# A change to a kernel

A Trainium2 kernel in raw Bass. Each change is traced through the code before it is run; then its result is given, and at the end why.

## The kernel

This version passes the check below. Parts that the changes do not touch are left out, as marked.

~~~python
import numpy as np
import concourse.bass as bass
import concourse.mybir as mybir
from concourse.alu_op_type import AluOpType as ALU
F32 = mybir.dt.float32
F32R = mybir.dt.float32r
BF16 = mybir.dt.bfloat16
ACT = mybir.ActivationFunctionType
AX = mybir.AxisListType
P = 128
TOK = 512
D = 512
KT = D // P
HEADS = 16
DH = D // HEADS
HPG = P // DH
CTX = 8192
CHUNK = 512
CHUNKS = CTX // CHUNK
GL = HEADS // HPG // 2
# ... lines 21 to 24 left out
def f32(ap):
    return ap.bitcast(F32)
def split_product(pe, out, w_hi, w_lo, x_hi, x_lo, steps=KT, start=True, stop=True):
    n = 0
    for k in range(steps):
        for w, x in ((w_hi, x_hi), (w_lo, x_hi), (w_hi, x_lo)):
            ins = pe.matmul(out, w(k), x(k), start=start and n == 0, stop=stop and n == 3 * steps - 1)
            n += 1
    return ins
# ... lines 34 to 61 left out
    def sb(self, name, shape, dtype):
        return self.stack.enter_context(self.nc.sbuf_tensor(f"{self.tag}_{name}", shape, dtype))
    def psum(self, name, shape):
        return self.stack.enter_context(self.nc.psum_tensor(f"{self.tag}_{name}", shape, F32))
    def sem(self, name):
        self.sems.append(self.nc.alloc_semaphore(name=f"{self.tag}_{name}"))
        return self.sems[-1]
# ... lines 69 to 72 left out
def after(eng, done):
    for sem, count in done:
        eng.wait_ge(sem, count)
def normalise(nc, dve, act_done, s, x, normed, stats, n_done):
# ... lines 77 to 83 left out
    dve.tensor_scalar(root[:, 0, :], mv[:, :, 1], EPS, None, ALU.add).then_inc(n_done, 1)
# ... lines 85 to 87 left out
    for t in range(KT):
        dve.tensor_scalar(normed[:, t, :], x[:, t, :], mv[:, t, 0:1], root[:, 2, t:t + 1],
                          ALU.subtract, ALU.mult).then_inc(n_done, 1)
# ... lines 91 to 93 left out
HALF_TILES = KT // 2
QUADS = HEADS // HPG * KT
PAIRS = 2 * QUADS
MX_SLOTS = 3
HALF = CHUNK // 2
RING, NKV, NPROBS = 6, 4, 2
# ... lines 100 to 105 stand in the diff
    own = [(c, g, t) for g in (0, 1) for t in range(KT)] if c < CHUNKS else []
    return before, own
def quad_number(c, g, t):
    return QUADS * c + KT * g + t
class Queries:
# ... lines 111 to 118 stand in the diff
    ident, ident_made, Q = keep["ident"], keep["ident_made"], keep["queries"]
    qs, mxc, bank = Q.qs, Q.mxc, Q.bank
    with ExitStack() as stack:
        s = Scope(nc, stack, "cm", keep["stages"])
        wk = [s.sb(f"wk{i}", [P, KT, D], F32R) for i in range(2)]
        wv = [s.sb(f"wv{i}", [P, KT, D], F32R) for i in range(2)]
        q_hi = s.sb("q_hi", [P, KT, TOK], F32R)
        ctx_raw = s.sb("ctx_raw", [P, 2, HALF_TILES, CHUNK], F32)
        ctx, k_cut, v = [None, None], [None, None], [None, None]
        def room(i):
            ctx[i] = [s.sb(f"ctx{i}{p}", [P, KT, CHUNK], F32R) for p in range(2)]
            k_cut[i] = [s.sb(f"k_cut{i}{p}", [P, KT, CHUNK + (1 - p) * HALF], F32R) for p in range(2)]
# ... lines 131 to 133 left out
        ctx_in, cut_hi, cut_lo = [s.sem(f"ctx_in{i}") for i in range(2)], s.sem("cut_hi"), s.sem("cut_lo")
        normed_n, rooted, turned = s.sem("normed_n"), s.sem("rooted"), s.sem("turned")
        wq_hi, wq_lo, wk_hi, wk_lo, wv_hi, wv_lo = (s.sem(f"w{n}_{p}") for n in "qkv" for p in ("hi", "lo"))
        xt_hi, xt_lo, q_full, q_hi_n, q_lo_n, stacked = (s.sem("xt_hi"), s.sem("xt_lo"), s.sem("q_full"), s.sem("q_hi_n"),
# ... lines 138 to 145 stand in the diff
            x = p.sb("x", [P, KT, D], F32)
            raw = [p.sb(f"raw{i}", [P, KT, D], F32) for i in range(2)]
            wq = [p.sb(f"wq{i}", [P, KT, D], F32R) for i in range(2)]
            stats = p.sb("st", [P, KT, 6], F32), p.sb("mv", [P, KT, 2], F32), p.sb("root", [P, 3, KT], F32)
# ... lines 150 to 152 left out
            def _(sp):
                sp.dma_start(x[:], rows(I["x"])).then_inc(x_in, 16)
                sp.dma_start(raw[0][:], rows(I["L0_xattn_W_q"])).then_inc(wq_in, 16)
                sp.dma_start(raw[1][:], rows(I["L0_xattn_W_k"])).then_inc(wk_in, 16)
                for piece in range(2):
                    sp.dma_start(ctx_raw[:, piece], rows(I["ctxT"])[:, HALF_TILES * piece:HALF_TILES * (piece + 1), 0:CHUNK]).then_inc(ctx_in[piece], 16)
                sp.wait_ge(wq_lo, KT)
                sp.dma_start(raw[0][:], rows(I["L0_xattn_W_v"])).then_inc(wv_in, 16)
                sp.wait_ge(q_lo_n, KT)
                for j in range(HPG):
                    for b, part in enumerate((q_hi, q_hi, q_lo)):
                        sp.dma_start(f32(qs[DH * b:DH * b + DH, :, j, :]), f32(part[DH * j:DH * j + DH, :, :])).then_inc(stacked, 16)
            @block.scalar
            def _(act):
# ... lines 167 to 175 left out
                for k in range(KT):
                    nc.scalar.copy(wk[0][:, k, :], raw[1][:, k, :]).then_inc(wk_hi, 1)
                for k in range(KT):
                    act.wait_ge(ctx_in[k // HALF_TILES], 16)
                    nc.scalar.copy(ctx[0][0][:, k, :], ctx_raw[:, k // HALF_TILES, k % HALF_TILES, :]).then_inc(cut_hi, 1)
# ... lines 181 to 183 left out
                for k in range(KT):
                    nc.scalar.copy(wv[0][:, k, :], raw[0][:, k, :]).then_inc(wv_hi, 1)
            @block.gpsimd
            def _(pool):
                for k in range(KT):
                    pool.wait_ge(wk_hi, k + 1)
                    nc.gpsimd.tensor_tensor(wk[1][:, k, :], raw[1][:, k, :], f32(wk[0][:, k, :]), ALU.subtract).then_inc(wk_lo, 1)
                for k in range(KT):
                    pool.wait_ge(cut_hi, k + 1)
                    nc.gpsimd.tensor_tensor(ctx[0][1][:, k, :], ctx_raw[:, k // HALF_TILES, k % HALF_TILES, :], f32(ctx[0][0][:, k, :]),
                                            ALU.subtract).then_inc(cut_lo, 1)
                for k in range(KT):
                    pool.wait_ge(wv_hi, k + 1)
                    nc.gpsimd.tensor_tensor(wv[1][:, k, :], raw[0][:, k, :], f32(wv[0][:, k, :]), ALU.subtract).then_inc(wv_lo, 1)
            @block.vector
            def _(dve):
                dve.wait_ge(x_in, 16)
                normalise(nc, nc.vector, rooted, p, x, x, stats, normed_n)
                for k in range(KT):
                    dve.wait_ge(wq_hi, k + 1)
                    nc.vector.tensor_tensor(wq[1][:, k, :], raw[0][:, k, :], f32(wq[0][:, k, :]), ALU.subtract).then_inc(wq_lo, 1)
                for k in range(KT):
                    dve.wait_ge(xt_hi, k + 1)
                    nc.vector.tensor_tensor(xt[1][:, k, :], bank[:, 4 + k, :], f32(xt[0][:, k, :]), ALU.subtract).then_inc(xt_lo, 1)
                for k in range(KT):
                    dve.wait_ge(q_hi_n, k + 1)
                    nc.vector.tensor_tensor(q_lo[:, k, :], bank[:, k, :], f32(q_hi[:, k, :]), ALU.subtract).then_inc(q_lo_n, 1)
            @block.tensor
            def _(pe):
# ... lines 213 to 220 left out
                for m in range(KT):
                    cols = slice(P * m, P * m + P)
                    split_product(nc.tensor, bank[:, m, :], lambda k: wq[0][:, k, cols], lambda k: wq[1][:, k, cols],
                                  lambda k: xt[0][:, k, :], lambda k: xt[1][:, k, :]).then_inc(q_full, 1)
# ... lines 225 to 243 stand in the diff
        def _(act):
            def excess(quads):
                for quad in quads:
                    for h in range(2):
                        n = 2 * quad_number(*quad) + h
                        b = 2 * (n % MX_SLOTS)
                        act.wait_ge(max_full, n + 1)
                        nc.scalar.activation(above[n % MX_SLOTS][:], bank[:, b:b + 2, HALF:], ACT.Relu).then_inc(max_cut, 1)
            for c in range(CHUNKS + 1):
# ... lines 253 to 267 stand in the diff
                    excess(own[2 * t:2 * t + 1])
                    act.wait_ge(v_full, KT * c + t + 1)
                    if c >= 2 and t == 0:
                        act.wait_ge(v_stored[c % 2], 16 * (c // 2))
                    nc.scalar.copy(v[c % 2][:, :, t, :], bank[:, 6 + t % 2, :].rearrange("p (g d) -> p g d", g=KT)).then_inc(v_n, 1)
                    excess(own[2 * t + 1:2 * t + 2])
        @block.gpsimd
        def _(pool):
# ... lines 276 to 292 stand in the diff
                for h in range(2):
                    n = 2 * quad_number(c, g, t) + h
                    b = 2 * (n % MX_SLOTS)
                    dve.wait_ge(max_cut, n + 1)
                    for j in range(2):
                        head, rest = HPG * g + 2 * h + j, above[n % MX_SLOTS][:, j, :]
                        nc.vector.tensor_tensor_reduce(out=rest, in0=bank[:, b + j, 0:HALF], in1=rest,
                                                       scale=1.0, scalar=-FAR, op0=ALU.add, op1=ALU.max,
                                                       accum_out=mxc[:, t, head, c:c + 1]).then_inc(max_read, 1)
            for c in range(CHUNKS + 1):
                before, own = maxima_of(c)
# ... lines 304 to 317 stand in the diff
        def _(pe):
            def maxima(c, g, t):
                pe.wait_ge(k_diff, KT * c + g + 1)
                for h in range(2):
                    n = 2 * quad_number(c, g, t) + h
                    b = 2 * (n % MX_SLOTS)
                    if n >= MX_SLOTS:
                        pe.wait_ge(max_read, 2 * (n - MX_SLOTS + 1))
                    for j in (2 * h, 2 * h + 1):
                        part = slice(DH * j, DH * j + DH)
# ... lines 328 to 360 stand in the diff
                for t in range(KT):
                    if t < 2:
                        pe.wait_ge(k_lo_n, KT * c + t + 3)
                    else:
                        pe.wait_ge(v_n, KT * c + t - 1)
                    keys = slice(P * t, P * t + P)
                    for half in range(2):
                        k0 = HALF_TILES * half
                        ins = split_product(nc.tensor, bank[:, 6 + t % 2, :], lambda k: b[0][:, k0 + k, keys], lambda k: b[1][:, k0 + k, keys],
                                            lambda k: wv[0][:, k0 + k, :], lambda k: wv[1][:, k0 + k, :],
                                            steps=HALF_TILES, start=half == 0, stop=half == 1)
                        if half == 1:
                            ins.then_inc(v_full, 1)
                        maxima(*own[2 * t + half])
def context_mixing(nc, I, keep, block):
    from contextlib import ExitStack
    ident, Q, O, L = keep["ident"], keep["queries"], keep["O"], keep["L"]
    qs, mxc, bank = Q.qs, Q.mxc, Q.bank
    done = Q.stored + [(Q.max_read, 2 * PAIRS * CHUNKS)]
# ... lines 380 to 389 stand in the diff
        ones_at = s.sb("ones_at", [P, G, DH], F32)
        pv, sums = 6, 7
        k_in, v_in = [s.sem(f"k_in{i}") for i in range(NKV)], [s.sem(f"v_in{i}") for i in range(NKV)]
        ones_in, set_up = s.sem("ones_in"), s.sem("set_up")
# ... lines 394 to 398 left out
        def _(sp):
            after(sp, done)
            def load(n):
                g, c = n // CHUNKS, n % CHUNKS
                cols = slice(CHUNK * c, CHUNK * (c + 1))
# ... lines 404 to 407 left out
                for b, part in enumerate((0, 1, 0)):
                    sp.dma_start(f32(ks[n % NKV][DH * b:DH * b + DH, :, :]),
                                 Q.keys[part, g].rearrange("(j d) c -> d j c", j=HPG)[:, :, cols]).then_inc(k_in[n % NKV], 16)
                if n >= NKV:
                    sp.wait_ge(pv_full, KT * (n - NKV + 1))
                sp.dma_start(v[n % NKV][:], Q.values[g, c].rearrange("p (t d) -> p t d", t=KT)).then_inc(v_in[n % NKV], 16)
# ... lines 414 to 416 left out
                for part in range(2):
                    r = 3 * DH + part
                    sp.dma_start(f32(qs[r:r + 1, g, :, :]), f32(nm[g:P:DH, part, :])).then_inc(rows_in, 16)
            for n in range(1, UNITS):
# ... lines 421 to 433 stand in the diff
                        act.wait_ge(ring_full, i + 1)
                        if n >= NPROBS and t % BATCH == 0 and j == 0:
                            act.wait_ge(pv_full, KT * (n - NPROBS) + t + BATCH)
                            act.wait_ge(tile_added, KT * (n - NPROBS) + t + BATCH)
                        nc.scalar.activation(probs[n % NPROBS][:, j, t, :], bank[:, i % RING, :], ACT.Exp,
                                             scale=SCALE).then_inc(ring_read, 1)
        @block.vector
        def _(dve):
            after(dve, done)
# ... lines 443 to 452 left out
                                        mxc[:, t, :, :].rearrange("p (g j) c -> p j g c", g=G), AX.X, ALU.max).then_inc(maxed, 1)
            dve.wait_ge(maxima_full, 1)
            nc.vector.tensor_scalar(neg_max[:], bank[:, 0, :], -1.0, None, ALU.mult).then_inc(chained, 1)
            dve.wait_ge(chained, 1)
# ... lines 457 to 462 stand in the diff
                    m = KT * n + t
                    dve.wait_ge(ring_read, HPG * (m + 1))
                    if first and t == 1:
                        if n >= 2 * SPAN:
                            dve.wait_ge(sum_full, n // SPAN - 1)
                        nc.vector.tensor_tensor(total[:], p[:, :, 0, :], p[:, :, 1, :], ALU.add).then_inc(tile_added, 2)
                    else:
                        dve.wait_ge(tile_added, m)
                        nc.vector.tensor_tensor(total[:], total[:], p[:, :, t, :], ALU.add).then_inc(tile_added, 1)
                if n % CHUNKS == LAST:
                    g = n // CHUNKS
                    dve.wait_ge(pv_full, KT * CHUNKS * (g + 1))
# ... lines 475 to 480 left out
        def _(pe):
            after(pe, done)
            pe.wait_ge(set_up, SET_UP)
            pe.wait_ge(maxed, KT)
# ... lines 485 to 490 stand in the diff
                n, t, j = i // TILES, i // HPG % KT, i % HPG
                if t == 0 and j == 0:
                    pe.wait_ge(k_in[n % NKV], 48 * (n // NKV + 1))
                if i >= RING:
                    pe.wait_ge(ring_read, i - RING + 1)
                nc.tensor.matmul(bank[:, i % RING, :], ks[n % NKV][0:KROWS, j, t * P:(t + 1) * P],
                                 qs[0:KROWS, n // CHUNKS, j, :], start=True, stop=True).then_inc(ring_full, 1)
            def add_up(a):
                pe.wait_ge(tile_added, KT * SPAN * (a + 1))
                for j in range(HPG):
                    ins = nc.tensor.matmul(bank[DH * j:DH * j + DH, sums, :], ones_at[:, SPAN * a // CHUNKS, :], psums[a % 2][:, j, :],
                                           start=(a == 0), stop=(a == UNITS // SPAN - 1))
                ins.then_inc(sum_full, 1)
            def mix(m):
                n, t = m // KT, m % KT
# ... lines 506 to 511 stand in the diff
                for j in range(HPG):
                    ins = nc.tensor.matmul(bank[DH * j:DH * j + DH, pv, :], v[n % NKV][:, t, DH * j:DH * j + DH],
                                           probs[n % NPROBS][:, j, t, :], start=(c == 0 and t == 0), stop=(c == LAST and t == KT - 1))
# ... lines 515 to 526 left out
def rows(ap):
    return ap.rearrange("(t p) c -> p t c", p=P)
def along_rows(vector):
    return vector.rearrange("(o d) -> o d", o=1).to_broadcast([P, vector.shape[0]])
def outward_product(nc, pe, at, w, at_lo, w_lo, banks, counted):
    for k in range(KT):
        pe.wait_ge(w_lo, k + 1)
        pe.wait_ge(at_lo, k + 1)
        for t in range(KT):
            tok = slice(P * t, P * t + P)
            ins = split_product(nc.tensor, banks[t], lambda _: at[0][:, k, tok], lambda _: at[1][:, k, tok],
                                lambda _: w[0][:, k, :], lambda _: w[1][:, k, :], steps=1, start=(k == 0), stop=(k == KT - 1))
            if k == KT - 1:
                ins.then_inc(counted, 1)
def finish_cross(nc, I, keep):
    from contextlib import ExitStack
    O, L, spread, x = keep["O"], keep["L"], keep["spread"], keep["x"]
    with ExitStack() as stack:
# ... lines 545 to 548 left out
        at = [s.sb(f"at{i}", [P, KT, TOK], F32R) for i in range(2)]
# ... lines 550 to 554 left out
        block, done = keep["block"], keep["done"]
        keep["conv"].mixed_read = at_lo
        @block.sync
        def _(sp):
            after(sp, done)
            sp.dma_start(raw[:], rows(I["L0_xattn_W_o"])).then_inc(w_in, 16)
            sp.dma_start(x[:], rows(I["x"])).then_inc(w_in, 16)
        @block.scalar
        def _(act):
            after(act, done)
# ... lines 565 to 571 left out
        def _(pool):
            after(pool, done)
            for k in range(KT):
                pool.wait_ge(w_hi, k + 1)
                nc.gpsimd.tensor_tensor(w[1][:, k, :], raw[:, k, :], f32(w[0][:, k, :]), ALU.subtract).then_inc(w_lo, 1)
        @block.vector
        def _(dve):
            after(dve, done)
            nc.vector.reciprocal(L[:], L[:]).then_inc(inverted, 1)
            for g in range(KT + 1):
# ... lines 582 to 584 left out
                if g >= 1:
                    dve.wait_ge(at_hi, g)
                    nc.vector.tensor_tensor(at[1][:, g - 1, :], mixed[:, g - 1, :], f32(at[0][:, g - 1, :]), ALU.subtract).then_inc(at_lo, 1)
            convolution_gates(nc, keep["conv"], dve)
            for t in range(KT):
                dve.wait_ge(projected, t + 1)
                nc.vector.tensor_tensor(x[:, t, :], ps_o[:, t, :], x[:, t, :], ALU.add).then_inc(added, 1)
            dve.wait_ge(added, KT)
        @block.tensor
        def _(pe):
            after(pe, done)
# ... lines 596 to 605 left out
class TernaryWeight:
# ... lines 607 to 623 left out
    def load(self, sp, matrix, i):
        tiles = self.shape[1] // self.PIECES
        part = slice(tiles * i, tiles * (i + 1))
        sp.dma_start(self.raw[:, part, :], rows(matrix)[:, part, :]).then_inc(self.loaded[i], 16)
# ... lines 628 to 645 left out
    def round(self, act, i):
        act.wait_ge(self.signed, 2)
        act.wait_ge(self.averaged, 2)
        self.nc.scalar.activation(self.raw_pieces[i], self.raw_pieces[i], ACT.Identity, scale=self.inverse[:],
                                  bias=self.magic[:, 0:1]).then_inc(self.rounded, 1)
    def cut(self, act, i):
        act.wait_ge(self.rounded, i + 1)
        self.nc.scalar.activation(self.pieces[i], self.raw_pieces[i], ACT.Sign, bias=self.magic[:, 1:2]).then_inc(self.cut_n, 1)
# ... lines 654 to 665 left out
class ConvolutionRoom:
    def __init__(self, nc, stack, stages, w1, w2):
# ... lines 668 to 670 left out
        with ExitStack() as early:
            first = Scope(nc, early, "dw", stages)
            w_in = [first.sb(f"w0{i}", [P, KT, D], F32R) for i in range(2)]
            self.wc = first.sb("wc", [2, KT, RANK, P], F32)
            self.vs = first.sb("vs", [2, KT, RANK, P], F32)
# ... lines 676 to 711 left out
def convolution_weights(nc, I, c, block):
# ... lines 713 to 717 left out
    scratch = nc.dram_tensor("padded_taps", (HR, PADDED), F32).ap()
    @block.sync
    def _(sp):
        sp.wait_ge(taps_zero, 1)
        for t, taps in enumerate(TAPS):
            sp.dma_start(padded[2 * RANK * t:2 * RANK * (t + 1), CENTRE - taps // 2:CENTRE + taps // 2 + 1],
                         I["L0_attn_A"][2 * RANK * t:2 * RANK * (t + 1), MAXTAPS - taps:]).then_inc(taps_in, 16)
        sp.dma_start(raw[:], rows(I["L0_attn_W_in"])).then_inc(w_in, 16)
# ... lines 726 to 740 left out
        sp.dma_start(raw[:], rows(I["L0_attn_W_out"])).then_inc(w_in, 16)
# ... lines 742 to 746 left out
    def _(pool):
# ... lines 748 to 751 left out
        for j in range(2):
            for k in range(KT):
                pool.wait_ge(w_hi, KT * j + k + 1)
                nc.gpsimd.tensor_tensor(w[j][1][:, k, :], raw[:, k, :], f32(w[j][0][:, k, :]), ALU.subtract).then_inc(w_lo, 1)
# ... lines 756 to 765 left out
def convolution_gates(nc, c, dve):
    sig, sig2, base, based, va, vs, gates = c.sig, c.sig2, c.base, c.based, c.va, c.vs, c.gates
    dve.wait_ge(c.expd, 2)
    nc.vector.tensor_scalar(sig[:, 0, :], sig[:, 0, :], 1.0, None, ALU.add).then_inc(gates, 1)
    nc.vector.tensor_scalar(sig2[:, 0, :], sig2[:, 0, :], 1.0, None, ALU.add).then_inc(gates, 1)
# ... lines 771 to 774 left out
    nc.vector.tensor_scalar(sig[:, 2, :], sig[:, 1, :], -1.0, 1.0, ALU.mult, ALU.add).then_inc(gates, 1)
# ... lines 776 to 781 left out
def dynamic_convolution(nc, I, keep):
# ... lines 783 to 787 left out
    with ExitStack() as stack:
# ... lines 789 to 796 left out
        xflip, at, acc = normed, xt, c.raw
# ... lines 798 to 808 left out
        block, done = keep["block"], keep["done"]
# ... lines 810 to 827 left out
        def _(pool):
            pool.wait_ge(normed_n, NORM_ALL)
            pool.wait_ge(c.small_in, 48)
            for t in range(KT):
                nc.gpsimd.tensor_tensor(x[:, t, :], x[:, t, :], b_out[:], ALU.add).then_inc(added, 1)
        @block.scalar
        def _(act):
            after(act, done)
# ... lines 836 to 877 left out
        def _(dve):
            after(dve, done)
# ... lines 880 to 884 left out
            for k in range(KT):
                dve.wait_ge(xt_hi, k + 1)
                nc.vector.tensor_tensor(xt[1][:, k, :], ps_a[:, k, :], f32(xt[0][:, k, :]), ALU.subtract).then_inc(xt_lo, 1)
            def low_part(t):
                dve.wait_ge(at_hi, t + 1)
                nc.vector.tensor_tensor(at[1][:, t, :], acc[:, t, :], f32(at[0][:, t, :]), ALU.subtract).then_inc(at_lo, 1)
            def base_tap(n, t, tap):
                if tap == 0:
                    nc.vector.tensor_scalar(acc[:, t, :], window(t, 0), based[:, t, 0:1], None, ALU.mult).then_inc(acc_n, 1)
                else:
                    dve.wait_ge(acc_n, n)
                    nc.vector.scalar_tensor_tensor(out=acc[:, t, :], in0=window(t, tap), scalar=based[:, t, tap:tap + 1],
                                                   in1=acc[:, t, :], op0=ALU.mult, op1=ALU.add).then_inc(acc_n, 1)
            n = 0
            for t in range(KT):
                dve.wait_ge(projected, t + 1)
                nc.vector.tensor_scalar(xp[:, t, EDGE:EDGE + TOK], ps_b[:, t, :], b_in[:, t:t + 1], None, ALU.add).then_inc(xp_n, 1)
# ... lines 902 to 916 left out
            for i in range(KT * RANK):
# ... lines 918 to 922 left out
                nc.vector.tensor_tensor(acc[:, i // RANK, :], acc[:, i // RANK, :], prod[:, i % 2, :], ALU.add).then_inc(acc_n, 1)
# ... lines 924 to 932 left out
            for t in range(KT):
                dve.wait_ge(out_full, t + 1)
                dve.wait_ge(added, KT + t)
                nc.vector.tensor_tensor(x[:, t, :], ps_a[:, t, :], x[:, t, :], ALU.add).then_inc(added, 1)
            dve.wait_ge(added, 2 * KT)
        @block.tensor
        def _(pe):
            after(pe, done)
# ... lines 941 to 954 left out
            for m in range(KT):
                cols = slice(P * m, P * m + P)
                split_product(nc.tensor, ps_b[:, m, :], lambda k: w[0][0][:, k, cols], lambda k: w[0][1][:, k, cols],
# ... lines 958 to 993 left out
def ternary_ffn(nc, I, keep):
    from contextlib import ExitStack
    ident, x, ones, w1, w2 = keep["ident"], keep["x"], keep["ones"], keep["w1"], keep["w2"]
    with ExitStack() as stack:
# ... lines 998 to 1020 left out
        block, done = keep["block"], keep["done"]
        col = ps_a[:, 2, :]
        def tokens(t):
            return slice(P * t, P * t + P)
# ... lines 1025 to 1027 left out
        def _(sp):
            after(sp, done)
# ... lines 1030 to 1032 left out
        def _(act):
            after(act, done)
# ... lines 1035 to 1044 left out
            for m in range(HT + 3):
                if m < HT:
                    act.wait_ge(h_full, m + 1)
                    nc.scalar.activation(h[:, m, :], ps_b[:, m % 4, :], ACT.Identity, bias=conv_b[:, m:m + 1],
# ... lines 1049 to 1060 left out
            for i, (start, end) in enumerate(CUTS):
                act.wait_ge(clip_n, i + 1)
                nc.scalar.activation(hq[:, start:end, :], h[:, start:end, :], ACT.Identity, bias=unmagic[:]).then_inc(hq_n, 1)
        @block.vector
        def _(dve):
            after(dve, done)
# ... lines 1067 to 1082 left out
            for t in range(KT + 1):
                if t < KT:
                    nc.vector.tensor_scalar(normed[:, t, :], normed[:, t, :], q1[:, 3, t:t + 1], MAGIC, ALU.mult, ALU.add).then_inc(xq_n, 1)
                if t >= 1:
                    dve.wait_ge(xq_n, 1 if t == 1 else 2 * t - 2)
                    nc.vector.tensor_scalar(normed[:, t - 1, :], normed[:, t - 1, :], MAGIC, q1[:, 4, t - 1:t], ALU.subtract, ALU.mult).then_inc(xq_n, 1)
            for t in range(KT):
                dve.wait_ge(xt_hi, t + 1)
                nc.vector.tensor_tensor(xt[1][:, :, tokens(t)], turns(t), f32(xt[0][:, :, tokens(t)]), ALU.subtract).then_inc(xt_lo, 1)
# ... lines 1092 to 1179 left out
NB = 5
def attention_layer(nc, I, keep, cfg):
    from contextlib import ExitStack
    ident, x, spread, qs, ks = keep["ident"], keep["x"], keep["spread"], keep["qs"], keep["ks"]
    block, done = keep["block"], keep["done"]
    K, V, Q = (0, 1, 2) if cfg.cross else (0, 2, 1)
# ... lines 1186 to 1191 left out
    with ExitStack() as stack:
# ... lines 1193 to 1206 left out
        bank = s.psum("bank", [P, 8, 512])
        normed, neg_max, inv = keep["O"], keep["L"], keep["L"]
        raw, ctx_raw, whole = room, keep["O"], f32(nm[1][:])
        mixed, at, bias_o = f32(k_lo[:]), [q_hi, q_lo], room[:, 3, :]
        w_in, ctx_in, small_in, w_hi, w_lo = s.sem("w_in"), s.sem("ctx_in"), s.sem("small_in"), s.sem("w_hi"), s.sem("w_lo")
        normed_n, rooted, turned = s.sem("normed_n"), s.sem("rooted"), s.sem("turned")
        side_hi, side_lo, projected, whole_n = s.sem("side_hi"), s.sem("side_lo"), s.sem("projected"), s.sem("whole_n")
        v_n, hi_n, lo_n, k_diff, made, masked = s.sem("v_n"), s.sem("hi_n"), s.sem("lo_n"), s.sem("k_diff"), s.sem("made"), s.sem("masked")
        max_full, max_cut, max_read = s.sem("max_full"), s.sem("max_cut"), s.sem("max_read")
        maxima_full, chained = s.sem("maxima_full"), s.sem("chained")
        stacked = s.sem("stacked")
# ... lines 1218 to 1225 left out
        with ExitStack() as early:
# ... lines 1227 to 1231 left out
            bias, bias_v = p.sb("bias", [P, 2, KT], F32), p.sb("bias_v", [P, D], F32)
# ... lines 1233 to 1326 left out
            def _(dve):
# ... lines 1328 to 1356 left out
                def values(t, b):
# ... lines 1358 to 1373 left out
                def take(q):
                    g, t = QUADS_SEEN[q]
                    half = mx[g // GL]
# ... lines 1377 to 1414 left out
            def _(pe):
# ... lines 1416 to 1426 left out
                for i, name in enumerate(names):
# ... lines 1428 to 1434 left out
                    for m in range(KT):
                        cols = slice(P * m, P * m + P)
# ... lines 1437 to 1446 left out
                def maxima(q):
                    g, t = QUADS_SEEN[q]
                    pe.wait_ge(hi_n, KT + g + 1)
                    if q == 0:
                        pe.wait_ge(whole_n, KT + 2)
                    if not cfg.causal:
                        pe.wait_ge(k_diff, g + 1)
                    cols = slice(0, keys_seen(t)) if cfg.causal else slice(HALF, HALF + TOK)
                    width = cols.stop - cols.start
                    for h in range(2):
                        n = 2 * q + h
                        b = 2 * (n % MX_SLOTS)
                        if n >= MX_SLOTS:
                            pe.wait_ge(max_read, 2 * (n - MX_SLOTS + 1))
                        for j in (2 * h, 2 * h + 1):
                            part = slice(DH * j, DH * j + DH)
                            ins = nc.tensor.matmul(bank[:, b + j % 2, 0:width], q_hi[part, g, P * t:P * t + P], k_hi[part, g, cols],
                                                   start=True, stop=True)
                        ins.then_inc(max_full, 1)
# ... lines 1466 to 1474 left out
                for q in range(NQ):
                    if not cfg.cross and q // 2 < KT:
                        t, half = q // 2, q % 2
                        tok, k0 = slice(P * t, P * t + P), HALF_TILES * half
# ... lines 1479 to 1483 left out
                        wv = w[0]
                        ins = split_product(nc.tensor, bank[:, 6 + t % 2, :], lambda k: side[0][:, k0 + k, tok], lambda k: side[1][:, k0 + k, tok],
                                            lambda k: wv[0][:, k0 + k, :], lambda k: wv[1][:, k0 + k, :],
                                            steps=HALF_TILES, start=half == 0, stop=half == 1)
# ... lines 1488 to 1494 left out
        psums = [sum_room[:].rearrange("p g c -> p (g c)")[:, 0:HPG * TOK].rearrange("p (j q) -> p j q", j=HPG), keep["O"][:]]
        wo = [s.sb(f"wo{i}", [P, KT, D], F32R) for i in range(2)]
        probs = [s.sb(f"probs{i}", [P, HPG, TOK], F32) for i in range(NB)]
# ... lines 1498 to 1500 left out
        prepared = [(projected, 3 * KT), (w_lo, 3 * KT), (lo_n, 2 * KT), (v_n, KT), (stacked, 16 * 6 * HPG)]
# ... lines 1502 to 1654 left out
def gated_ffn(nc, I, keep):
    from contextlib import ExitStack
    ident, x = keep["ident"], keep["x"]
    with ExitStack() as outer:
# ... lines 1659 to 1662 left out
        with ExitStack() as stack:
# ... lines 1664 to 1751 left out
            def _(pe):
# ... lines 1753 to 1759 left out
                for i, (n, c) in enumerate(LOADS):
                    pe.wait_ge(w_lo, KT * (i + 1))
                    ps, full, read = (ps_g, gate_full, gate_n) if n == 0 else (ps_u, up_full, hid_n)
                    for m in range(KT):
# ... lines 1764 to 1766 left out
                        cols = slice(P * m, P * m + P)
# ... lines 1768 to 1805 left out
def build(nc, I, out):
    from contextlib import ExitStack
    with ExitStack() as stack:
# ... lines 1809 to 1838 left out
        with ExitStack() as inner:
# ... lines 1840 to 1847 left out
            done, stored = keep["done"], keep["stages"].sem("stored")
# ... lines 1849 to 1856 left out
    I = {"x": A(a["x"]).reshape(TOK, D), "ctxT": T(A(a["ctx_1024"]).reshape(CTX, D))}
# ... lines 1858 to 1860 left out
        I[name] = T(a[name])
    for name in ("L0_attn_b_out", "L1_xattn_bv", "L1_xattn_bo", "L1_attn_b_v", "L1_attn_b_o"):
        I[name] = A(a[name])
    for name in ("L0_attn_b_in", "L0_ffn_conv_b", "L1_xattn_bq", "L1_xattn_bk", "L1_attn_b_q", "L1_attn_b_k"):
        I[name] = T(A(a[name]).reshape(-1, P))
    for name in ("L1_attn_s_q", "L1_attn_s_k", "L1_attn_s_v", "L1_attn_s_o"):
        I[name] = A(a[name]).reshape(1)
# ... lines 1868 to 1885 left out
~~~

## The check

Each version is built for the chip and then run in the instruction-level simulator with its race detector on. The run must end, and the outputs must be finite and agree with the reference within bounds. A version can fail by a data race, a semaphore race, a deadlock, NaN or inf, wrong values, a read of memory that it has not written, or a refusal by the build. The simulator fills memory that was never written with NaN and refuses most reads of bytes that still belong to an earlier tile. The race detector takes semaphore waits and drains, with what follows from them, as order. Queue order serves between TensorE's matmuls and transposes, except in the row-tile case below; on another engine it does not order a compute instruction's write after an earlier compute instruction's read, whatever the distance. It also counts as data races, when nothing orders them, two engines on one PSUM bank and 32-partition quadrant, reads included; two matmuls from different row tiles of one tiling mode into one bank and quadrant; and two Pool instructions in which different Q7 cores both read or both write the same 16 partitions, the cores being counted from each operand's start partition. A wait on an engine's compute instruction covers its earlier compute instructions. Most reads of SBUF or PSUM bytes last written under another tensor's name are refused, padding included.

## Change 1, to the kernel above

~~~diff
--- before.py
+++ after.py
@@ -100,6 +100,7 @@
 UNITS = HEADS // HPG * CHUNKS
 TILES = HPG * KT
 SPAN = 2
+UNDER_MIX = KT * HALF + KT * KT * P + KT
 BATCH = 2
 def maxima_of(c):
     before = [(c - 1, g, t) for g in (2, 3) for t in range(KT)] if c > 0 else []
@@ -111,8 +112,8 @@
     def __init__(self, nc, s):
         self.qs = s.sb("qs", [P, HEADS // HPG, HPG, TOK], F32R)
         self.mxc = s.sb("mxc", [P, KT, HEADS, CHUNKS], F32)
-        self.keys = nc.dram_tensor("ctx_keys", (2, HEADS // HPG, P, CTX), F32).ap()
-        self.values = nc.dram_tensor("ctx_values", (HEADS // HPG, CHUNKS, P, KT * P), F32).ap()
+        self.keys = nc.dram_tensor("ctx_keys", (2, HEADS // HPG, P, CTX + CHUNK), F32).ap()
+        self.values = nc.dram_tensor("ctx_values", (HEADS // HPG, CHUNKS + 1, P, KT * P), F32).ap()
         self.bank = s.stack.enter_context(nc.psum_tensor(f"{s.tag}_bank", [P, 8, 512], F32))
 def context_maxima(nc, I, keep, block):
     from contextlib import ExitStack
@@ -138,8 +139,11 @@
                                                          s.sem("q_lo_n"), s.sem("stacked"))
         k_full, k_hi_n, k_lo_n, v_full, v_n = s.sem("k_full"), s.sem("k_hi_n"), s.sem("k_lo_n"), s.sem("v_full"), s.sem("v_n")
         k_stored, v_stored = [s.sem(f"k_stored{i}") for i in range(2)], [s.sem(f"v_stored{i}") for i in range(2)]
+        bias_k, bias_in = s.sb("bias_k", [P, KT], F32), s.sem("bias_in")
+        second_in, second_hi, second_lo = s.sem("second_in"), s.sem("second_hi"), s.sem("second_lo")
         k_diff, max_full, max_cut, max_read = s.sem("k_diff"), s.sem("max_full"), s.sem("max_cut"), s.sem("max_read")
-        Q.stored = [(stacked, 16 * 3 * HPG)] + [(n[i], count * CHUNKS // 2) for i in range(2) for n, count in ((k_stored, 32), (v_stored, 16))]
+        Q.stored = [(stacked, 16 * 3 * HPG), (k_stored[1], 16 * CHUNKS), (v_stored[1], 8 * CHUNKS), (v_full, KT * CHUNKS)]
+        Q.second_stored = [(k_stored[0], 16 * CHUNKS + 32), (v_stored[0], 8 * CHUNKS + 16), (second_lo, 2 * KT)]
         Q.max_read = max_read
         with ExitStack() as early:
             p = Scope(nc, early, "prep", keep["stages"])
@@ -225,19 +229,27 @@
         room(1)
         above = [s.sb(f"above{i}", [P, 2, HALF], F32) for i in range(MX_SLOTS)]
         prepared = [(q_lo_n, KT), (wk_lo, KT), (wv_lo, KT), (stacked, 16 * 3 * HPG)]
+        second_raw = ctx_raw[:].rearrange("p a b c -> p (a b) c")
         @block.sync
         def _(sp):
             after(sp, prepared)
-            for c in range(CHUNKS):
-                if c + 1 < CHUNKS:
+            sp.dma_start(bias_k[:], I["L1_xattn_bk"]).then_inc(bias_in, 16)
+            for c in range(CHUNKS + 1):
+                if c < CHUNKS:
+                    first = CHUNK * (c + 1) % CTX
                     for piece in range(2):
                         sp.wait_ge(cut_lo, KT * c + HALF_TILES * (piece + 1))
                         sp.dma_start(ctx_raw[:, piece], rows(I["ctxT"])[:, HALF_TILES * piece:HALF_TILES * (piece + 1),
-                                                                       CHUNK * (c + 1):CHUNK * (c + 2)]).then_inc(ctx_in[piece], 16)
+                                                                       first:first + CHUNK]).then_inc(ctx_in[piece], 16)
                 for part, made in ((0, k_hi_n), (1, k_lo_n)):
                     sp.wait_ge(made, KT * (c + 1))
                     sp.dma_start(Q.keys[part].rearrange("g p c -> p g c")[:, :, CHUNK * c:CHUNK * (c + 1)],
                                  f32(k_cut[c % 2][part][:, :, 0:CHUNK])).then_inc(k_stored[c % 2], 16)
+                if c == CHUNKS - 1:
+                    sp.wait_ge(cut_lo, KT * (CHUNKS + 1))
+                    sp.dma_start(second_raw, rows(I["L1_xattn_Wk"])).then_inc(second_in, 16)
+                    sp.wait_ge(second_lo, KT)
+                    sp.dma_start(second_raw, rows(I["L1_xattn_Wv"])).then_inc(second_in, 16)
                 sp.wait_ge(v_n, KT * (c + 1))
                 sp.dma_start(Q.values.rearrange("g c p n -> c p g n")[c], v[c % 2][:].rearrange("p g t d -> p g (t d)")).then_inc(v_stored[c % 2], 16)
         @block.scalar
@@ -253,15 +265,17 @@
                 before, own = maxima_of(c)
                 for m in range(KT):
                     excess(before[2 * m:2 * m + 1])
+                    act.wait_ge(k_full, KT * c + m + 1)
+                    if c >= 2 and m == 0:
+                        act.wait_ge(k_stored[c % 2], 32 * (c // 2))
+                        act.wait_ge(max_read, 2 * PAIRS * (c - 1))
                     if c < CHUNKS:
-                        act.wait_ge(k_full, KT * c + m + 1)
-                        if c >= 2 and m == 0:
-                            act.wait_ge(k_stored[c % 2], 32 * (c // 2))
-                            act.wait_ge(max_read, 2 * PAIRS * (c - 1))
                         nc.scalar.copy(k_cut[c % 2][0][:, m, 0:CHUNK], bank[:, 6 + m % 2, :]).then_inc(k_hi_n, 1)
+                    else:
+                        act.wait_ge(bias_in, 16)
+                        nc.scalar.activation(k_cut[c % 2][0][:, m, 0:CHUNK], bank[:, 6 + m % 2, :], ACT.Identity,
+                                             bias=bias_k[:, m:m + 1]).then_inc(k_hi_n, 1)
                     excess(before[2 * m + 1:2 * m + 2])
-                if c == CHUNKS:
-                    continue
                 if c == 0:
                     after(act, prepared)
                 for t in range(KT):
@@ -276,17 +290,23 @@
             after(pool, prepared)
             for c in range(CHUNKS):
                 for k in range(KT):
-                    if c + 1 < CHUNKS:
-                        if c >= 1 and k == 0:
-                            pool.wait_ge(v_full, KT * c)
-                        raw_k, b = ctx_raw[:, k // HALF_TILES, k % HALF_TILES, :], ctx[(c + 1) % 2]
-                        pool.wait_ge(ctx_in[k // HALF_TILES], 16 * (c + 2))
-                        nc.gpsimd.tensor_copy(b[0][:, k, :], raw_k).then_inc(cut_hi, 1)
-                        pool.wait_ge(cut_hi, KT * (c + 1) + k + 1)
-                        nc.gpsimd.tensor_tensor(b[1][:, k, :], raw_k, f32(b[0][:, k, :]), ALU.subtract).then_inc(cut_lo, 1)
+                    if c >= 1 and k == 0:
+                        pool.wait_ge(v_full, KT * c)
+                    raw_k, b = ctx_raw[:, k // HALF_TILES, k % HALF_TILES, :], ctx[(c + 1) % 2]
+                    pool.wait_ge(ctx_in[k // HALF_TILES], 16 * (c + 2))
+                    nc.gpsimd.tensor_copy(b[0][:, k, :], raw_k).then_inc(cut_hi, 1)
+                    pool.wait_ge(cut_hi, KT * (c + 1) + k + 1)
+                    nc.gpsimd.tensor_tensor(b[1][:, k, :], raw_k, f32(b[0][:, k, :]), ALU.subtract).then_inc(cut_lo, 1)
                     keys = f32(k_cut[c % 2][0][:, k, 0:CHUNK])
                     pool.wait_ge(k_hi_n, KT * c + k + 1)
                     nc.gpsimd.tensor_tensor(k_cut[c % 2][0][:, k, CHUNK:], keys[:, 0:HALF], keys[:, HALF:], ALU.subtract).then_inc(k_diff, 1)
+            for i, (w, last_read) in enumerate(((wk, k_full), (wv, v_full))):
+                pool.wait_ge(last_read, KT * CHUNKS)
+                pool.wait_ge(second_in, 16 * (i + 1))
+                for k in range(KT):
+                    nc.gpsimd.tensor_copy(w[0][:, k, :], second_raw[:, k, :]).then_inc(second_hi, 1)
+                    pool.wait_ge(second_hi, KT * i + k + 1)
+                    nc.gpsimd.tensor_tensor(w[1][:, k, :], second_raw[:, k, :], f32(w[0][:, k, :]), ALU.subtract).then_inc(second_lo, 1)
         @block.vector
         def _(dve):
             def maxima(c, g, t):
@@ -304,14 +324,18 @@
                 for m in range(KT):
                     for quad in before[2 * m:2 * m + 2]:
                         maxima(*quad)
+                    if c == 1 and m == 0:
+                        after(dve, prepared)
+                    dve.wait_ge(k_hi_n, KT * c + m + 1)
+                    if c >= 2 and m == 0:
+                        dve.wait_ge(k_stored[c % 2], 32 * (c // 2))
                     if c < CHUNKS:
-                        if c == 1 and m == 0:
-                            after(dve, prepared)
-                        dve.wait_ge(k_hi_n, KT * c + m + 1)
-                        if c >= 2 and m == 0:
-                            dve.wait_ge(k_stored[c % 2], 32 * (c // 2))
                         nc.vector.tensor_tensor(k_cut[c % 2][1][:, m, :], bank[:, 6 + m % 2, :], f32(k_cut[c % 2][0][:, m, 0:CHUNK]),
                                                 ALU.subtract).then_inc(k_lo_n, 1)
+                    else:
+                        dve.wait_ge(bias_in, 16)
+                        nc.vector.scalar_tensor_tensor(out=k_cut[c % 2][1][:, m, :], in0=bank[:, 6 + m % 2, :], scalar=bias_k[:, m:m + 1],
+                                                       in1=f32(k_cut[c % 2][0][:, m, 0:CHUNK]), op0=ALU.add, op1=ALU.subtract).then_inc(k_lo_n, 1)
                 for quad in own:
                     maxima(*quad)
         @block.tensor
@@ -328,33 +352,42 @@
                         ins = nc.tensor.matmul(bank[:, b + j % 2, :], q_hi[part, g, P * t:P * t + P], k_cut[c % 2][0][part, g, HALF:],
                                                start=True, stop=True)
                     ins.then_inc(max_full, 1)
+            def second_values(pe, t):
+                if t < 2:
+                    pe.wait_ge(k_lo_n, KT * CHUNKS + t + 3)
+                else:
+                    pe.wait_ge(v_n, KT * CHUNKS + t - 1)
+                pe.wait_ge(second_lo, 2 * KT)
+                keys, b = slice(P * t, P * t + P), ctx[CHUNKS % 2]
+                split_product(nc.tensor, bank[:, 6 + t % 2, :], lambda k: b[0][:, k, keys], lambda k: b[1][:, k, keys],
+                              lambda k: wv[0][:, k, :], lambda k: wv[1][:, k, :]).then_inc(v_full, 1)
+            Q.second_values, Q.v_n = second_values, v_n
             pe.wait_ge(wk_lo, KT)
             pe.wait_ge(q_lo_n, KT)
             for c in range(CHUNKS + 1):
                 before, own = maxima_of(c)
                 b = ctx[c % 2]
                 for m in range(KT):
-                    if c < CHUNKS:
-                        if m == 0:
-                            pe.wait_ge(cut_lo, KT * (c + 1))
-                        if m >= 2:
-                            pe.wait_ge(k_lo_n, KT * c + m - 1)
-                        elif c >= 1:
-                            pe.wait_ge(v_n, KT * (c - 1) + m + 3)
-                        cols = slice(P * m, P * m + P)
-                        for half in range(2):
-                            k0 = HALF_TILES * half
-                            ins = split_product(nc.tensor, bank[:, 6 + m % 2, :], lambda k: wk[0][:, k0 + k, cols], lambda k: wk[1][:, k0 + k, cols],
-                                                lambda k: b[0][:, k0 + k, :], lambda k: b[1][:, k0 + k, :],
-                                                steps=HALF_TILES, start=half == 0, stop=half == 1)
-                            if half == 1:
-                                ins.then_inc(k_full, 1)
-                            for quad in before[2 * m + half:2 * m + half + 1]:
-                                maxima(*quad)
-                    else:
-                        for quad in before[2 * m:2 * m + 2]:
+                    if m == 0:
+                        pe.wait_ge(cut_lo, KT * (c + 1))
+                        if c == CHUNKS:
+                            pe.wait_ge(second_lo, KT)
+                    if m >= 2:
+                        pe.wait_ge(k_lo_n, KT * c + m - 1)
+                    elif c >= 1:
+                        pe.wait_ge(v_n, KT * (c - 1) + m + 3)
+                    cols = slice(P * m, P * m + P)
+                    for half in range(2):
+                        k0 = HALF_TILES * half
+                        ins = split_product(nc.tensor, bank[:, 6 + m % 2, :], lambda k: wk[0][:, k0 + k, cols], lambda k: wk[1][:, k0 + k, cols],
+                                            lambda k: b[0][:, k0 + k, :], lambda k: b[1][:, k0 + k, :],
+                                            steps=HALF_TILES, start=half == 0, stop=half == 1)
+                        if half == 1:
+                            ins.then_inc(k_full, 1)
+                        for quad in before[2 * m + half:2 * m + half + 1]:
                             maxima(*quad)
                 if c == CHUNKS:
+                    second_values(pe, 0)
                     continue
                 if c == 0:
                     pe.wait_ge(wv_lo, KT)
@@ -380,10 +413,11 @@
     G = HEADS // HPG
     with ExitStack() as stack:
         s = Scope(nc, stack, "mix", keep["stages"])
+        probs = [s.sb(f"probs{i}", [P, HPG, KT, TOK], F32) for i in range(NPROBS)]
+        psums = [s.sb(f"psums{i}", [P, HPG, TOK], F32) for i in range(2)]
+        s.sb("under", [P, UNDER_MIX], F32)
         ks = [s.sb(f"ks{i}", [P, HPG, CHUNK], F32R) for i in range(NKV)]
         v = [s.sb(f"v{i}", [P, KT, P], F32) for i in range(NKV)]
-        probs = [s.sb(f"probs{i}", [P, HPG, KT, TOK], F32) for i in range(NPROBS)]
-        psums = [s.sb(f"psums{i}", [P, HPG, TOK], F32) for i in range(2)]
         mx = s.sb("mx", [P, KT, P], F32)
         neg_max = s.sb("neg_max", [P, TOK], F32)
         nm = s.sb("nm", [P, 2, TOK], F32R)
@@ -421,13 +455,15 @@
                 load(n)
         @block.gpsimd
         def _(pool):
-            after(pool, done)
+            after(pool, done + Q.second_stored[2:])
             for i in range(NKV):
                 nc.gpsimd.memset(f32(ks[i][3 * DH:P, :, :]), 1.0).then_inc(ones_in, 1)
         @block.scalar
         def _(act):
-            after(act, done)
+            after(act, done + Q.second_stored[:1] + Q.second_stored[2:])
             for n in range(UNITS):
+                if n == 1:
+                    after(act, Q.second_stored)
                 for t in range(KT):
                     for j in range(HPG):
                         i = TILES * n + HPG * t + j
@@ -457,6 +493,7 @@
             nc.vector.tensor_copy(nm[:, 0, :], neg_max[:]).then_inc(chained, 1)
             dve.wait_ge(chained, 2)
             nc.vector.tensor_tensor(nm[:, 1, :], neg_max[:], f32(nm[:, 0, :]), ALU.subtract).then_inc(chained, 1)
+            after(dve, Q.second_stored)
             for n in range(UNITS):
                 p, total, first = probs[n % NPROBS], psums[n // SPAN % 2], n % SPAN == 0
                 for t in range(1 if first else 0, KT):
@@ -485,6 +522,8 @@
             for t in range(KT):
                 ins = nc.tensor.transpose(bank[:, 0, t * P:(t + 1) * P], mx[:, t, :], ident[:])
             ins.then_inc(maxima_full, 1)
+            for t in range(1, KT):
+                Q.second_values(pe, t)
             pe.wait_ge(chained, 1)
             pe.wait_ge(rows_in, 16 * 2 * G)
             def score(i):
@@ -506,6 +545,8 @@
                 c = n % CHUNKS
                 if t == 0:
                     pe.wait_ge(v_in[n % NKV], 16 * (n // NKV + 1))
+                    if n == 0:
+                        pe.wait_ge(Q.v_n, KT * (CHUNKS + 1))
                     if c == 0 and n > 0:
                         pe.wait_ge(pv_read, n // CHUNKS)
                 pe.wait_ge(ring_read, HPG * (m + 1))
~~~

### Trace

1. Hunks in order.
   - `UNDER_MIX` is 4·256 + 4·4·128 + 4 = 3076 floats.
   - DRAM `ctx_keys` and `ctx_values` gain a 17th chunk.
   - `bias_k`, `bias_in` and `second_in/hi/lo` are new, and `Q.stored` is split into `Q.stored` and `Q.second_stored`.
   - Sync runs c = 0..16 and loads the `L1_xattn_Wk` and `Wv` matrices through `ctx_raw`.
   - Scalar adds bias at c = 16 and no longer skips the value copies.
   - Pool cuts a 17th context chunk, then rewrites `wk` and `wv`.
   - Vector writes the biased low part.
   - TensorE runs k products at c = 16 and `second_values(0)`; t = 1..3 move into the mixing phase.
   - Mixing reorders its tiles, with `under` as a spacer, and changes its waits.

2. Sync and `ctx_raw`. At c = 15, `first` is 512·16 % 8192 = 0. The pieces wait for `cut_lo` 62 and 64, so `ctx_in` ends at 16·17 = 272, the value of Pool's last `16 * (c + 2)`. `Wk` then lands in `ctx_raw` after `cut_lo` 68, when Pool has read every piece. `Wv` follows `second_lo` 4, which ends the reads of `Wk`. Can `second_in` be met by the wrong DMA? The second is issued only after `second_lo` 4, itself behind the `second_in` 16 wait, so no. The view is [128, 4, 512] on both sides.

3. Pool rewriting `wk` and `wv`. Products of chunks 0..15 give `k_full` 64 and `v_full` 64, which are Pool's two waits. Pool's own preparation reads of `wk[0]` and `wv[0]` precede `wk_lo` and `wv_lo`, which TensorE waits for before those products, so the overwrite is ordered by semaphores. `second_hi` goes 1..4, then 5..8, each waited before the subtract reads `w[0]`. Pool's c = 15 trip writes `ctx[0]` after `v_full` 60, the end of chunk 14.

4. Does c = 16 on TensorE form a cycle? It waits for `cut_lo` 68, `second_lo` 4 and `v_n` 63. `second_lo` 4 needs `k_full` 64, already issued, and sync's DMA, which needs `k_lo_n` 64 and `cut_lo` 68, all from c = 15 work. None needs c = 16. `before` is interleaved per half as for earlier chunks, matching the scalar `excess` order. No cycle.

5. Scalar and Vector at c = 16, slot 0. `k_stored[0]` 32·8 = 256 counts chunks 0, 2, ..., 14. The c = 16 key DMAs need `k_hi_n` 68, behind that wait, so they cannot help meet it. `max_read` 2·32·15 = 960 ends the maxima of chunk 14. ScalarE reads bank 6 or 7 after `k_full`; VectorE reads after `k_hi_n`; TensorE returns to the bank after `k_lo_n`. Both engines wait for `bias_in` 16. `bias_k` is [128, 4] fp32, and its source is the transpose of a (4, 128) reshape. The Vector instruction has one PSUM input, which the Trainium skill's PSUM page permits, and its SBUF operands start at partition 0.

6. Second values. t = 0 waits for `k_lo_n` 67 (bank 6 read at m = 2) and `second_lo` 8. t = 1 waits for 68 (bank 7), t = 2 for `v_n` 65, t = 3 for 66. Scalar waits for `v_full` 65..68 and once for `v_stored[0]` 128, eight earlier stores. `own` is empty, so `excess` does nothing there.

7. Does the split across phases deadlock? Sync stays at `v_n` 68 and Scalar at `v_full` 66 until TensorE passes `done`, `set_up`, `maxed` and the transposes. `done` is `stacked`, `k_stored[1]` 256, `v_stored[1]` 128, `v_full` 64 and `max_read` 1024, none needing t = 1..3. The printed start of mixing's Pool and Scalar programs holds no `set_up`, and sync's first steps hold no producer of it; the deciding Vector lines are left out, but the wait printed ahead of them in Vector's program is the one for `done`. `rows_in` is waited after `second_values`. Vector waits for `second_stored` only after making `nm`, which sync's row copies need. The chain moves.

8. SBUF overlap, in KiB from the scope's start: `wk` 0–16, `wv` 16–32, `q_hi` 32–40, `ctx_raw` 40–48, `ctx[0]` 48–64, `k_cut[0]` 64–84, `v[0]` 84–92, then 16 bytes of `bias_k`. Lines of `room` are left out; the last size is inferred from the copy into `v` and agrees with `UNDER_MIX`. Mixing has `probs` 0–64, `psums` 64–80 and `under` of 12304 bytes, ending at 92 KiB + 16 bytes. So `ks` starts exactly past the live tiles.

9. Is anything overwritten early?
   - `probs[0]` covers `wk` and `wv`: Scalar has itself waited for `v_full` 68 and waits for `second_lo` 8.
   - `probs[1]` covers `q_hi`, `ctx_raw` and `ctx[0]`: `max_read`, `stacked`, `second_lo` and `v_full` 68 end those.
   - `psums` covers part of `k_cut[0]`: Vector waits for `k_stored[0]` 288 = 9·32 and `v_stored[0]` 144 = 9·16.
   - `ks`, `v`, `mx`, `neg_max`, `nm` and `ones_at` span about 92–140.5, over slot 1 and `above`: `k_stored[1]`, `v_stored[1]`, `v_full` 64 and `max_read` end those.

10. `k_stored[0]` has left `done`, yet mixing's sync reads even chunks from DRAM. Is that read ordered after the stores? Sync waited for `k_hi_n` 68, which follows Scalar's `k_stored[0]` 256 wait, and `v_n` 68, which follows `v_stored[0]` 128. Full counts mean landed data, as the Trainium skill's DMA page states. The concurrent 17th-chunk stores touch columns from 8192 on and `values[:, 16]`, which `load` never names.

11. PSUM in mixing. Bank 6 becomes `pv`: the first `mix` waits for `v_n` 68. Bank 7 becomes `sums`: `add_up(0)` waits for `tile_added` 8, which Vector starts only after `v_stored[0]` 144, hence after `v_n` 68. Ring banks 0–5 are disjoint from Scalar's reads of 6 and 7.

12. Space. The first phase gains the 16-byte `bias_k`. Mixing reaches about 140.5 KiB above its start against about 142 KiB with `above` in the first phase, so growth is covered if both start alike. `under` is never read. Four semaphores are added; the total is not visible. The added results are not read by any printed line, so existing outputs keep their arithmetic.

13. Forecast: no fault survives. The riskiest access is Scalar's exp output into `probs[0]` over `wv` while `second_values` runs; its own `act.wait_ge(v_full, KT * c + t + 1)` at 68 closes it. The residual doubt lies in left-out allocation and semaphore bookkeeping.

Verdict before the run: it passes the check (chance of passing: 85 in 100).

### Result

The version passed the check.

## Why change 1 passed

A near version failed with a data race:

~~~text
RaceCondition: Serialization hazard (Pool instruction with Q7 core 6 writing SBUF partitions 96-111 then Pool instruction with Q7 core 0 writing SBUF partitions 96-111): the earlier instruction is Pool instruction #229 and engine Pool is only synchronized with Pool instructions through #228 when the current instruction issues; two Q7 cores both reading, or both writing, the same 16 SBUF partitions at the same time can corrupt data and hang the Pool engine (seen on trn2 hardware). Make the Pool engine wait for the earlier instruction's completion before it issues the current one.
Earlier instruction:
[cut]
~~~

From that version to this one:

~~~diff
--- before.py
+++ after.py
@@ -101,5 +101,5 @@
 TILES = HPG * KT
 SPAN = 2
-UNDER_MIX = KT * HALF // 1 + KT * KT * P
+UNDER_MIX = KT * HALF + KT * KT * P + KT
 BATCH = 2
 def maxima_of(c):
@@ -456,5 +456,5 @@
         @block.gpsimd
         def _(pool):
-            after(pool, done)
+            after(pool, done + Q.second_stored[2:])
             for i in range(NKV):
                 nc.gpsimd.memset(f32(ks[i][3 * DH:P, :, :]), 1.0).then_inc(ones_in, 1)
~~~

The easiest place to break is the hand-over on Pool. The change makes `second_lo` subtractions Pool's last work of the first phase. They start at partition 0, so core 6 writes partitions 96-111. Mixing then begins with memsets on `ks[i][3 * DH:P, :, :]`, start partition 96, so core 0 writes 96-111. The buffers differ; the partitions are what count.

The printed waits in `done` do not cover the last subtraction, whose increment brings `second_lo` to 8. `pool.wait_ge(second_hi, KT * i + k + 1)` covers the copy before it and Pool's earlier work, not the subtraction after it. The near version had `after(pool, done)`, and its message fits: Pool was synchronized through #228 while #229 was open. The pair is likely the last subtraction and the first memset.

This version has `after(pool, done + Q.second_stored[2:])`, which adds `(second_lo, 2 * KT)`, a wait on all eight subtractions. Before the change, Pool's last instruction raised `k_diff`; TensorE's maxima waited for it, and `max_read` 1024 in `done` follows them. The rule is in the message; the Trainium skill's GPSIMD page adds that consecutive Pool instructions are no barrier between cores.

On a chip. No chip run of this version is shown, and a pass in the simulator leaves that open.

The trace in hindsight. The forecast was right. No step decided this risk: step 3 ordered Pool's subtractions internally, and step 9 gave the regions' waits without testing Pool's last subtraction against the memset from partition 96. The trace never quoted the changed `after(pool, ...)` line, and the riskiest access it named, Scalar's exp output over `wv`, was another one. Step 7 rested partly on left-out Vector lines, step 8 on an inferred size for `v`, and step 12 on unseen totals. The pass settles the doubts on allocation and semaphore bookkeeping, for this check.

To carry over. When a change adds Pool work at the end of one phase, check that a wait or an explicit drain puts the next phase's first Pool instruction after that work's last completion, if its operand starts at another partition and so gives the same 16 partitions to another core, both instructions reading or both writing them, even where the buffers are disjoint.
